# Rescheduling the WKV step across engines: numerator scanned in place, logarithm moved to another buffer, K-transpose copy moved to the scalar engine, residual and norm work reordered

A Trainium2 kernel in raw Bass, reviewed for correctness before it was run.

## The reference

~~~python
import numpy as np
import jax
import jax.numpy as jnp
def _softmax(x, axis=-1):
    return jax.nn.softmax(x, axis=axis)
def _gelu(x):
    return jax.nn.gelu(x, approximate=True)
def _silu(x):
    return jax.nn.silu(x)
def _sigmoid(x):
    return jax.nn.sigmoid(x)
def _layernorm(x, axis=-1, eps=1e-05):
    m = jnp.mean(x, axis=axis, keepdims=True)
    v = jnp.var(x, axis=axis, keepdims=True)
    return (x - m) / jnp.sqrt(v + eps)
def _scatter_add(tgt, idx, src, axis=0):
    return tgt.at[idx].add(src)
def _segment_sum(src, seg, n):
    return jax.ops.segment_sum(src, seg, n)
kernel_name = 'mk_decoder_postln_d1_seqx_r4_5f543e'
def setup_inputs(seed: int=0):
    np.random.seed(seed)
    _w = jnp.asarray
    def _rec_inputs():
        import jax
        import jax.numpy as jnp
        _rk = jax.random.key(seed)
        x = 0.0001212 + 1 * jax.random.normal(jax.random.fold_in(_rk, 1), (4, 512, 512), jnp.float32)
        _lenS = 512 - jax.random.randint(jax.random.fold_in(_rk, 7), (4,), 0, max(1, 512 // 4) + 1, jnp.int32)
        _lenS2 = 512 - jax.random.randint(jax.random.fold_in(_rk, 8), (4,), 0, max(1, 512 // 4) + 1, jnp.int32)
        _ctx_2048P = jax.random.normal(jax.random.fold_in(_rk, 11), (4, 16, 512), jnp.float32)
        _ctx_2048c = jax.random.dirichlet(jax.random.fold_in(_rk, 511), 0.3 * jnp.ones((16,), jnp.float32), (4, 512))
        _ctx_2048t = jnp.einsum('bsk,bkd->bsd', _ctx_2048c, _ctx_2048P)
        _ctx_2048t = _ctx_2048t * jax.lax.rsqrt(jnp.mean(jnp.square(_ctx_2048t)) + 1e-12) * 0.953939
        ctx_2048 = 0.000173663 + 1.0001 * (_ctx_2048t + 0.3 * jax.random.normal(jax.random.fold_in(_rk, 611), (4, 512, 512), jnp.float32))
        return (x, ctx_2048)
    x, ctx_2048 = _rec_inputs()
    def _L0_attn_setup():
        import jax, jax.numpy as jnp
        import numpy as np
        import math
        EPS = 1e-05
        N_HEAD = 16
        def act_quant(x):
            scale = 127.0 / jnp.clip(jnp.max(jnp.abs(x), axis=-1, keepdims=True), EPS)
            q = jnp.clip(jnp.round(x * scale), -128.0, 127.0) / scale
            return x + jax.lax.stop_gradient(q - x)
        def bit_linear(x, W):
            s = jnp.clip(jnp.mean(jnp.abs(W)), EPS)
            Wq = jnp.clip(jnp.round(W / s), -1.0, 1.0) * s
            Wq = W + jax.lax.stop_gradient(Wq - W)
            return x @ Wq.T
        key = jax.random.key(seed)
        ks = jax.random.split(key, 5)
        B, T, C = (2, 512, 512)
        x = jax.random.normal(ks[0], (B, T, C), dtype=jnp.float32)
        std = 1.0 / math.sqrt(C)
        Wq = jax.random.normal(ks[1], (C, C), dtype=jnp.float32) * std
        Wk = jax.random.normal(ks[2], (C, C), dtype=jnp.float32) * std
        Wv = jax.random.normal(ks[3], (C, C), dtype=jnp.float32) * std
        Wp = jax.random.normal(ks[4], (C, C), dtype=jnp.float32) * std
        return {'x': x, 'Wq': Wq, 'Wk': Wk, 'Wv': Wv, 'Wp': Wp}
    _L0_attn_all = _L0_attn_setup()
    _L0_attn_in = {k: v for k, v in _L0_attn_all.items() if k in ('Wq', 'Wk', 'Wv', 'Wp')}
    del _L0_attn_all
    def _L0_xattn_setup():
        import jax, jax.numpy as jnp
        import numpy as np
        B_DIM, T_DIM, C_DIM = (16, 256, 512)
        def _wkv(w, u, k, v):
            Bn, Tn, Cn = k.shape
            NEG_INF = jnp.float32(-1e+38)
            def step(carry, kv_t):
                p, q, o = carry
                kt, vt = kv_t
                no = jnp.maximum(o, u + kt)
                A = jnp.exp(o - no)
                E = jnp.exp(u + kt - no)
                y = (A * p + E * vt) / (A * q + E)
                no2 = jnp.maximum(w + o, kt)
                A2 = jnp.exp(w + o - no2)
                E2 = jnp.exp(kt - no2)
                return ((A2 * p + E2 * vt, A2 * q + E2, no2), y)
            init = (jnp.zeros((Bn, Cn), k.dtype), jnp.zeros((Bn, Cn), k.dtype), jnp.full((Bn, Cn), NEG_INF, k.dtype))
            kT = jnp.moveaxis(k, 1, 0)
            vT = jnp.moveaxis(v, 1, 0)
            _, yT = jax.lax.scan(step, init, (kT, vT))
            return jnp.moveaxis(yT, 0, 1)
        key = jax.random.key(seed)
        k1, k2, k3, k4 = jax.random.split(key, 4)
        w = -jnp.exp(jax.random.normal(k1, (C_DIM,), jnp.float32))
        u = jax.random.normal(k2, (C_DIM,), jnp.float32)
        k = jax.random.normal(k3, (B_DIM, T_DIM, C_DIM), jnp.float32)
        v = jax.random.normal(k4, (B_DIM, T_DIM, C_DIM), jnp.float32)
        return {'B': B_DIM, 'T': T_DIM, 'C': C_DIM, 'w': w, 'u': u, 'k': k, 'v': v}
    _L0_xattn_all = _L0_xattn_setup()
    _L0_xattn_in = {k: v for k, v in _L0_xattn_all.items() if k in ('w', 'u')}
    del _L0_xattn_all
    def _L0_ffn_setup():
        import jax, jax.numpy as jnp
        import numpy as np
        HIDDEN = 512
        INTER = 1408
        B, S = (2, 512)
        def _ternary(key, shape):
            return jax.random.randint(key, shape, -1, 2).astype(jnp.float32)
        key = jax.random.key(seed)
        ks = jax.random.split(key, 7)
        x = jax.random.normal(ks[0], (B, S, HIDDEN), dtype=jnp.float32)
        gate_w = _ternary(ks[1], (INTER, HIDDEN))
        up_w = _ternary(ks[2], (INTER, HIDDEN))
        down_w = _ternary(ks[3], (HIDDEN, INTER))
        gate_s = jax.random.uniform(ks[4], (INTER,), minval=0.01, maxval=0.1, dtype=jnp.float32)
        up_s = jax.random.uniform(ks[5], (INTER,), minval=0.01, maxval=0.1, dtype=jnp.float32)
        down_s = jax.random.uniform(ks[6], (HIDDEN,), minval=0.01, maxval=0.1, dtype=jnp.float32)
        return {'x': x, 'gate_w': gate_w, 'up_w': up_w, 'down_w': down_w, 'gate_s': gate_s, 'up_s': up_s, 'down_s': down_s}
    _L0_ffn_all = _L0_ffn_setup()
    _L0_ffn_in = {k: v for k, v in _L0_ffn_all.items() if k in ('gate_w', 'up_w', 'down_w', 'gate_s', 'up_s', 'down_s')}
    del _L0_ffn_all
    return {'x': x, 'ctx_2048': ctx_2048, 'L0_attn_Wq': _L0_attn_in['Wq'], 'L0_attn_Wk': _L0_attn_in['Wk'], 'L0_attn_Wv': _L0_attn_in['Wv'], 'L0_attn_Wp': _L0_attn_in['Wp'], 'L0_xattn_w': _L0_xattn_in['w'], 'L0_xattn_u': _L0_xattn_in['u'], 'L0_ffn_gate_w': _L0_ffn_in['gate_w'], 'L0_ffn_up_w': _L0_ffn_in['up_w'], 'L0_ffn_down_w': _L0_ffn_in['down_w'], 'L0_ffn_gate_s': _L0_ffn_in['gate_s'], 'L0_ffn_up_s': _L0_ffn_in['up_s'], 'L0_ffn_down_s': _L0_ffn_in['down_s']}
def reference(x, ctx_2048, L0_attn_Wq, L0_attn_Wk, L0_attn_Wv, L0_attn_Wp, L0_xattn_w, L0_xattn_u, L0_ffn_gate_w, L0_ffn_up_w, L0_ffn_down_w, L0_ffn_gate_s, L0_ffn_up_s, L0_ffn_down_s):
    import jax
    import jax.numpy as jnp
    def _L0_attn_ref(x, Wq, Wk, Wv, Wp):
        import jax, jax.numpy as jnp
        import numpy as np
        import math
        EPS = 1e-05
        N_HEAD = 16
        def act_quant(x):
            scale = 127.0 / jnp.clip(jnp.max(jnp.abs(x), axis=-1, keepdims=True), EPS)
            q = jnp.clip(jnp.round(x * scale), -128.0, 127.0) / scale
            return x + jax.lax.stop_gradient(q - x)
        def bit_linear(x, W):
            s = jnp.clip(jnp.mean(jnp.abs(W)), EPS)
            Wq = jnp.clip(jnp.round(W / s), -1.0, 1.0) * s
            Wq = W + jax.lax.stop_gradient(Wq - W)
            return x @ Wq.T
        B, T, C = x.shape
        H = N_HEAD
        D = C // H
        xq = act_quant(x)
        def heads(t):
            return t.reshape(B, T, H, D).transpose(0, 2, 1, 3)
        q = act_quant(heads(bit_linear(xq, Wq)))
        k = act_quant(heads(bit_linear(xq, Wk)))
        v = act_quant(heads(bit_linear(xq, Wv)))
        scores = jnp.einsum('bhtd,bhsd->bhts', q, k) * (1.0 / math.sqrt(D))
        w = act_quant(jax.nn.softmax(scores, axis=-1))
        y = act_quant(jnp.einsum('bhts,bhsd->bhtd', w, v))
        y = y.transpose(0, 2, 1, 3).reshape(B, T, C)
        y = act_quant(bit_linear(y, Wp))
        return y
    def _L0_xattn_ref(B, T, C, w, u, k, v):
        import jax, jax.numpy as jnp
        import numpy as np
        B_DIM, T_DIM, C_DIM = (16, 256, 512)
        def _wkv(w, u, k, v):
            Bn, Tn, Cn = k.shape
            NEG_INF = jnp.float32(-1e+38)
            def step(carry, kv_t):
                p, q, o = carry
                kt, vt = kv_t
                no = jnp.maximum(o, u + kt)
                A = jnp.exp(o - no)
                E = jnp.exp(u + kt - no)
                y = (A * p + E * vt) / (A * q + E)
                no2 = jnp.maximum(w + o, kt)
                A2 = jnp.exp(w + o - no2)
                E2 = jnp.exp(kt - no2)
                return ((A2 * p + E2 * vt, A2 * q + E2, no2), y)
            init = (jnp.zeros((Bn, Cn), k.dtype), jnp.zeros((Bn, Cn), k.dtype), jnp.full((Bn, Cn), NEG_INF, k.dtype))
            kT = jnp.moveaxis(k, 1, 0)
            vT = jnp.moveaxis(v, 1, 0)
            _, yT = jax.lax.scan(step, init, (kT, vT))
            return jnp.moveaxis(yT, 0, 1)
        return _wkv(w, u, k, v)
    def _L0_ffn_ref(x, gate_w, up_w, down_w, gate_s, up_s, down_s):
        import jax, jax.numpy as jnp
        import numpy as np
        HIDDEN = 512
        INTER = 1408
        B, S = (2, 512)
        def _ternary(key, shape):
            return jax.random.randint(key, shape, -1, 2).astype(jnp.float32)
        b, s, h = x.shape
        xf = x.reshape(b * s, h)
        g = jnp.einsum('th,ih->ti', xf, gate_w) * gate_s
        u = jnp.einsum('th,ih->ti', xf, up_w) * up_s
        hdn = jax.nn.silu(g) * u
        out = jnp.einsum('ti,hi->th', hdn, down_w) * down_s
        return out.reshape(b, s, -1)
    x = _layernorm(x + _L0_attn_ref(x, L0_attn_Wq, L0_attn_Wk, L0_attn_Wv, L0_attn_Wp), axis=-1)
    x = _layernorm(x + _L0_xattn_ref(4, 512, 512, L0_xattn_w, L0_xattn_u, x, ctx_2048), axis=-1)
    x = _layernorm(x + _L0_ffn_ref(x, L0_ffn_gate_w, L0_ffn_up_w, L0_ffn_down_w, L0_ffn_gate_s, L0_ffn_up_s, L0_ffn_down_s), axis=-1)
    return x
_drawn_inputs = setup_inputs
def setup_inputs(seed=0):
    import zlib
    import numpy as np
    out = dict(_drawn_inputs(seed))
    spreads = {}
    factors = {'L0_attn_Wq': 3.775, 'L0_attn_Wk': 3.478}
    for name, (base, spread) in spreads.items():
        noise = np.random.default_rng([zlib.crc32(name.encode()), seed]).standard_normal(out[name].shape)
        drawn = base * np.exp(spread * noise) if base else spread * noise
        out[name] = jnp.asarray(drawn.astype(out[name].dtype))
    for name, factor in factors.items():
        out[name] = (out[name] * factor).astype(out[name].dtype)
    return out
~~~

## The kernel before

This version passed the check below.

Parts that the change does not touch are left out, as marked.

~~~python
from contextlib import ExitStack
from math import sqrt
import concourse.bass as bass
from concourse import mybir
F32 = mybir.dt.float32
F16 = mybir.dt.float16
ACT = mybir.ActivationFunctionType
ALU = mybir.AluOpType
AX = mybir.AxisListType
P = 128
B, T, C = 4, 512, 512
H, HD = 16, 32
INTER = 1408
NT = T // P
NC = C // P
NI = INTER // P
PAIRS = H // 2
UNITS = NT * H
T_LAG, V_LAG = 4, 6
QMAX = 127.0
EPS = 1e-5
ROUND = 1.5 * 2.0 ** 23
ROUND16 = 1024.0
KV_RANGE = 32.0
Y_RANGE = 256.0
X_RANGE = 1024.0
Q, K, V = 0, 1, 2
PROJECT_STEPS = 12
def due(value):
    return not isinstance(value, int) or value > 0
def decoder_layer(nc, x, ctxT, wT, decay, bonus, gateT, upT, downT, gate_s, up_s, down_s, out):
    with ExitStack() as stack:
        def sb(name, shape, dt=F32):
            return stack.enter_context(nc.sbuf_tensor(name, shape, dt))
        def sem(name):
            return stack.enter_context(nc.semaphore(name))
# ... lines 37 to 95 left out
        w_int = wide[:, 2:4, :].bitcast(F16).rearrange("p a (s c) -> p (a s) c", s=2)
        wT_int = wide[:, 4, :].bitcast(F16).rearrange("p (s c) -> p s c", s=2)
        kv_val = arena[:, 10:12, :].rearrange("p k c -> p (k c)")
        q_int = arena[:, 8:10, :].bitcast(F16)
        k_pair = sb("k_pair", [P, 2, H, 2, HD], F16)
        v_pair = sb("v_pair", [P, NT, H, 2, HD], F16)
        kT = sb("kT", [P, PAIRS, T], F16)
        qT_even = sb("qT_even", [P, PAIRS, T], F16)
        qT_odd = sb("qT_odd", [P, PAIRS, T], F16)
        sc = sb("sc", [P, UNITS])
        neg_max = sb("neg_max", [P, 4])
        exp_bias = sb("exp_bias", [P, 4])
        e_sum = sb("e_sum", [P, UNITS])
        y_scale, y_max, y_real, y_inv, y_quant, y_rel = (
            sb(name, [P, H]) for name in ("y_scale", "y_max", "y_real", "y_inv", "y_quant", "y_rel"))
        y_top, y_topinv, z_step, z_max, z_real, z_inv, z_quant, z_deq = (
            sb(name, [P, 1]) for name in ("y_top", "y_topinv", "z_step", "z_max", "z_real", "z_inv", "z_quant", "z_deq"))
        y_scaled, y_norm, z_shift = (arena[:, i, :] for i in range(3))
        y_pair = arena[:, 3, :].bitcast(F16)
        yT_pair = arena[:, 4, :].bitcast(F16)
        stats, mean_var, var_eps, rstd = ([sb(f"{name}{i}", [P, 2, n]) for i in range(2)]
                                          for name, n in (("stats", 6), ("mean_var", 2), ("var_eps", 1), ("rstd", 1)))
        e_past, e_now, ev_now = (arena[:, NC * i:NC * (i + 1), :] for i in range(3))
        ev_past, scan_p = wide[:, 0:NC, :], wide[:, NC:, :]
        scan_q = rows
        vT = sb("vT", [P, NC, T])
        x2_pair = q_int
        x2T = sb("x2T", [P, 2 * NC, T], F16)
        o_tile = sb("o_tile", [P, 2, T])
        silu, hidden = o_tile[:, 0, :], o_tile[:, 1, :]
        below = o_tile[:].rearrange("p k c -> p (k c)").bitcast(F16)
        w_abs = x2T[:].rearrange("p (s k) c -> p s (k c)", s=2)
        hT = sb("hT", [P, NI, 2, T], F16)
        banks = [stack.enter_context(nc.psum_tensor(f"bank{i}", [P, C], F32)) for i in range(2)]
        score_bank = stack.enter_context(nc.psum_tensor("score_bank", [P, 4, C], F32))
        turn_bank = stack.enter_context(nc.psum_tensor("turn_bank", [P, 2, C], F32))
        turn16 = turn_bank[:, :, :].bitcast(F16)
        FG, FU = banks
        pool_passed = sem("pool_passed")
# ... lines 135 to 229 left out
        NW = 4
        def staged(m):
            return stage[:, m % 3, :].rearrange("p (k c) -> p k c", c=C)
        SLICES_A = NT + 2
# ... lines 234 to 263 left out
        def _(pool):
# ... lines 265 to 271 left out
            g.memset(qT_odd[:], 0.0).then_inc(zero_rows, 1)
            pool.wait_ge(zero_rows, 1)
            g.affine_select(out=ident16[:], in_=ident16[:], compare_op=ALU.not_equal, fill=1.0, base=0,
                            pattern=[[-1, P]], channel_multiplier=1)
            g.affine_select(out=ident32[:], in_=ident32[:], compare_op=ALU.not_equal, fill=1.0, base=0,
                            pattern=[[-1, P]], channel_multiplier=1).then_inc(constants, 1)
            def reduce_gu():
                pool.wait_ge(gu_ready, 1)
                g.partition_all_reduce(gu_all[:], gu_max[:], P, bass.bass_isa.ReduceOp.max).then_inc(gu_all_ready, 1)
            def round_x(b, t):
                n = b * NT + t
                pool.wait_ge(x_shifted, n + 1)
                if due(n - 1):
                    pool.wait_ge(xT_done, n - 1)
                apart(pool, pool_passed)
                g.tensor_scalar(x_int[:, t % 2, :], x_shift[:, t % 2, :], -ROUND, 1.0, ALU.add,
                                ALU.mult).then_inc(x_rounded, 1)
            def attention_inputs(b):
                round_x(b, 0)
                pool.wait_ge(gx_ready, b + 1)
                apart(pool, pool_passed)
                g.partition_all_reduce(gx_all[:], gx[:], P, bass.bass_isa.ReduceOp.max).then_inc(gx_all_ready, 1)
                round_x(b, 1)
                for step in range(NT + 2):
# ... lines 296 to 299 left out
                    if step < NT:
                        t = step
                        n = b * NT + t
                        pool.wait_ge(qkv_shifted, n + 1)
                        if due(n - 1):
                            pool.wait_ge(qT_done, n - 1)
                        apart(pool, pool_passed)
                        g.tensor_scalar(q_int[:, t % 2, :].rearrange("p (h s d) -> p h s d", s=2, d=HD),
                                        scaled[:, t % 2, 0:C].rearrange("p (h d) -> p h d", d=HD).unsqueeze(2).to_broadcast([P, H, 2, HD]),
                                        -ROUND, 1.0, ALU.add, ALU.mult).then_inc(q_ready, 1)
                        pool.wait_ge(kv_high_ready, b * NT + t + 1)
                        for w, pair in enumerate((k_pair[:, t % 2], v_pair[:, t])):
                            last = g.tensor_tensor(pair[:, :, 1, :], kv_val[:, w * C:(w + 1) * C].rearrange("p (h d) -> p h d", d=HD),
# ... lines 313 to 315 left out
            def unit(b, i):
                k = ring(i)
                pool.wait_ge(exp_done, number(b, i) + 1)
                if due(turn_number(b, i) - 3):
                    pool.wait_ge(turned, turn_number(b, i) - 3)
                apart(pool, pool_passed)
                g.tensor_scalar(w_int[:, k % 4, :], e_row[:, k % 2, :], QMAX, ROUND16, ALU.mult,
                                ALU.add).then_inc(weights_rounded, 1)
            def row_bias(b, i):
                k = ring(i)
                pool.wait_ge(max_done, number(b, i) + 1)
                g.tensor_tensor(exp_bias[:, k % 4:k % 4 + 1], neg_max[:, k % 4:k % 4 + 1], sc[:, bass.ds(unit_index(i), 1)],
                                ALU.mult).then_inc(bias_done, 1)
# ... lines 329 to 334 left out
            def attention(b):
# ... lines 336 to 349 left out
                root(0, b * 2 * NT + 2, 0)
                ffn_slice(b - 1, SLICES_A + 2)
                add_x(b, 3)
                ffn_slice(b - 1, SLICES_A + 3)
                root(0, b * 2 * NT + 3, 1)
                ffn_slice(b - 1, SLICES_A + 4)
            def project(b, t, step):
                n = b * NT + t
                if isinstance(t, int) and t < 0:
                    return
                if step == 12:
                    pool.wait_ge(y_high_ready, n + 1)
                    g.tensor_tensor(y_pair[:, C:], y_norm, y_pair[:, 0:C], ALU.subtract).then_inc(y_pair_ready, 1)
            def add_x(b, t):
                pool.wait_ge(z_val_ready, b * NT + t + 1)
                g.tensor_tensor(x1_rows[:, t, :], x1_rows[:, t, :], x_in[:, t, :], ALU.add).then_inc(x1_sum_ready, 1)
            def root(which, n, t):
                pool.wait_ge(var_ready[which], n + 1)
                g.tensor_tensor(rstd[which][:, t % 2, :], var_eps[which][:, t % 2, :], minus_half[:],
                                ALU.pow).then_inc(rstd_ready[which], 1)
            def weigh_values(b, c):
                n = b * NC + c
                pool.wait_ge(e_past_ready, n + 1)
                g.tensor_tensor(ev_past[:, c, :], e_past[:, c, :], vT[:, c, :], ALU.mult).then_inc(ev_past_ready, 1)
                pool.wait_ge(e_now_ready, n + 1)
                g.tensor_tensor(ev_now[:, c, :], e_now[:, c, :], vT[:, c, :], ALU.mult).then_inc(ev_now_ready, 1)
            def check_denominator(b, c):
                pool.wait_ge(first_reciprocal, b * NC + c + 1)
                g.tensor_tensor(e_now[:, c, 1:], scan_q[:, c, 0:T - 1], e_past[:, c, 1:],
                                ALU.mult).then_inc(reciprocal_checked, 1)
            def x2_low(b, t):
                pool.wait_ge(x2_high_ready, b * NT + t + 1)
                g.tensor_tensor(x2_pair[:, t % 2, C:], x2_rows[:, t, :], x2_pair[:, t % 2, 0:C],
                                ALU.subtract).then_inc(x2_pair_ready, 1)
            def second_root(b, t):
                root(0, b * 2 * NT + NT + t, t)
            def wkv(b):
                pool.wait_ge(ctx_loaded, (b + 1) * 16)
                for c in range(NC):
                    weigh_values(b, c)
                add_residual(b - 1, 0)
                check_denominator(b, 0)
                check_denominator(b, 1)
                third_root(b - 1, 0)
                add_residual(b - 1, 1)
                check_denominator(b, 2)
                third_root(b - 1, 1)
                check_denominator(b, 3)
                add_residual(b - 1, 2)
                second_root(b, 0)
                second_root(b, 1)
                third_root(b - 1, 2)
                x2_low(b, 0)
                x2_low(b, 1)
                add_residual(b - 1, 3)
                second_root(b, 2)
                second_root(b, 3)
                x2_low(b, 2)
                third_root(b - 1, 3)
                x2_low(b, 3)
            def ffn_slice(b, k):
                if isinstance(b, int) and b < 0:
                    return
                pool.wait_ge(hidden_high_ready, b * NI + k + 1)
                g.tensor_tensor(hT[:, k, 1, :], hidden, hT[:, k, 0, :], ALU.subtract).then_inc(hidden_pair_ready, 1)
            def add_residual(b, t):
                if isinstance(b, int) and b < 0:
                    return
                pool.wait_ge(down_read, b * NT + t + 1)
                g.tensor_tensor(o_tile[:, t % 2, :], o_tile[:, t % 2, :], x2_rows[:, t, :], ALU.add).then_inc(out_summed, 1)
            def third_root(b, t):
                if isinstance(b, int) and b < 0:
                    return
                root(1, b * NT + t, t)
            pool.wait_ge(w_loaded[V], 16)
            for (src, dst), loaded in zip(ffn_weights, ffn_loaded):
                g.dma_start(dst[:], src).then_inc(loaded, 16)
# ... lines 427 to 440 left out
        def _(act):
# ... lines 442 to 452 left out
            def shift_x(b, t):
# ... lines 454 to 458 left out
                a.activation(x_shift[:, t % 2, :], x_in[:, t, :], ACT.Identity,
                             scale=xs[:, t:t + 1], bias=round_bias[:]).then_inc(x_shifted, 1)
            def copy_xT(b, t):
                n = b * NT + t
                act.wait_ge(xT_done, n + 1)
                if due(n - 1):
                    act.wait_ge(qkv_done, n - 1)
                a.copy(xT[:, t % 2, :], turn16[:, 0, 0:NC * P]).then_inc(xT_copied, 1)
            def attention_inputs(b):
                shift_x(b, 0)
                shift_x(b, 1)
                copy_xT(b, 0)
                for step in range(NT + 2):
                    if step + 1 < NT:
                        copy_xT(b, step + 1)
                    if step + 2 < NT:
                        shift_x(b, step + 2)
                    if step >= 2:
                        t = step - 2
                        act.wait_ge(qT_done, b * NT + t + 1)
                        a.copy(qT_even[0:P // 2, :, t * P:(t + 1) * P],
                               turn16[0:P // 2, 1, :].rearrange("p (j q) -> p j q", q=P))
                        a.copy(qT_odd[P // 2:, :, t * P:(t + 1) * P],
                               turn16[P // 2:, 1, :].rearrange("p (j q) -> p j q", q=P)).then_inc(qT_copied, 1)
                    if step:
                        hidden_high(b - 1, step - 1)
                    silu_gate(b - 1, step)
                    if step < NT:
                        t = step
                        n = b * NT + t
                        act.wait_ge(scaled_done, n + 1)
                        a.activation(scaled[:, t % 2, :], scaled[:, t % 2, :], ACT.Identity,
                                     bias=round_bias[:]).then_inc(qkv_shifted, 1)
                        act.wait_ge(kv_val_ready, n + 1)
                        if due(n - 1):
                            act.wait_ge(kT_done, n - 1)
                        for w, pair in enumerate((k_pair[:, t % 2], v_pair[:, t])):
                            last = a.copy(pair[:, :, 0, :], kv_val[:, w * C:(w + 1) * C].rearrange("p (h d) -> p h d", d=HD))
                        last.then_inc(kv_high_ready, 1)
                    if isinstance(b, int) and step == NT - 1:
                        sum_weight(NW - 1)
                        act.wait_ge(small_loaded, 80)
                        a.activation(exp_dec[:], dec[:], ACT.Exp).then_inc(decay_exp, 1)
                hidden_high(b - 1, SLICES_A - 1)
            def unit(b, i):
# ... lines 504 to 508 left out
                a.activation(e_row[:, k % 2, :], score_bank[:, k % 4, :], ACT.Exp, bias=exp_bias[:, k % 4:k % 4 + 1],
                             scale=sc[:, at], accum_out=e_sum[:, at]).then_inc(exp_done, 1)
            def copy_y(b, i):
                act.wait_ge(turned, turn_number(b, i) + 3)
# ... lines 513 to 546 left out
            def project(b, t, step):
# ... lines 548 to 554 left out
                if step == 11:
                    act.wait_ge(y_norm_ready, n + 1)
                    a.copy(y_pair[:, 0:C], y_norm).then_inc(y_high_ready, 1)
                if step == 15:
                    act.wait_ge(yT_done, n + 1)
                    a.copy(yT_pair, turned_y.bitcast(F16)).then_inc(yT_copied, 1)
                if step == 21:
                    act.wait_ge(z_quant_ready, n + 1)
                    a.activation(z_shift, product, ACT.Identity, scale=z_quant[:], bias=round_bias[:]).then_inc(z_shifted, 1)
            def wkv(b):
                for c in range(NC):
                    act.wait_ge(x1T_done, b * NC + c + 1)
                    a.activation(e_past[:, c, :], score_bank[:, c, :], ACT.Exp, bias=bon_past[:, c:c + 1]).then_inc(e_past_ready, 1)
                    a.activation(e_now[:, c, :], score_bank[:, c, :], ACT.Exp, bias=bon_now[:, c:c + 1]).then_inc(e_now_ready, 1)
                for c in range(NC):
                    act.wait_ge(denominator_ready, b * NC + c + 1)
                    act.wait_ge(ev_now_ready, b * NC + c + 1)
                    a.activation(e_now[:, c, 1:], scan_q[:, c, 0:T - 1], ACT.Ln).then_inc(log_ready, 1)
                for c in range(NC):
                    act.wait_ge(log_ready, b * NC + c + 1)
                    a.activation(e_past[:, c, 1:], e_now[:, c, 1:], ACT.Exp, scale=-1.0).then_inc(first_reciprocal, 1)
                store(b - 1, 0)
                store(b - 1, 1)
                for t in range(NT + 1):
                    if t < NT:
                        n = b * NT + t
                        act.wait_ge(x2_ready, n + 1)
                        if due(n - 1):
                            act.wait_ge(x2T_done, n - 1)
                        a.copy(x2_pair[:, t % 2, 0:C], x2_rows[:, t, :]).then_inc(x2_high_ready, 1)
                        if t == 2:
                            store(b - 1, 2)
                    if t:
                        act.wait_ge(x2T_done, b * NT + t)
                        a.copy(x2T[:, :, (t - 1) * P:t * P],
                               score_bank[:, t - 1, :].bitcast(F16).rearrange("p (g q) -> p g q", q=P)).then_inc(x2T_copied, 1)
                store(b - 1, NT - 1)
# ... lines 592 to 596 left out
            def silu_gate(b, k):
                if isinstance(b, int) and b < 0:
                    return
                act.wait_ge(gate_done, b * NI + k + 1)
                if k:
                    act.wait_ge(hidden_ready, b * NI + k)
                if k == 0:
                    for stored in out_stored:
                        act.wait_ge(stored, b * (NT // 2) * 16 + 1)
                a.activation(silu, FG[:], ACT.Silu, scale=gs_n[:, k:k + 1]).then_inc(silu_done, 1)
            def hidden_high(b, k):
                if isinstance(b, int) and b < 0:
                    return
                act.wait_ge(hidden_ready, b * NI + k + 1)
                a.copy(hT[:, k, 0, :], hidden).then_inc(hidden_high_ready, 1)
            attention_inputs(0)
            attention(0)
# ... lines 614 to 628 left out
        def _(pe):
# ... lines 630 to 638 left out
            def attention_inputs(b):
# ... lines 640 to 645 left out
                for step in range(NT + 2):
# ... lines 647 to 661 left out
                    if step >= 2:
# ... lines 663 to 667 left out
                        else:
                            pe.wait_ge(kT_copied, n)
                        for j in range(PAIRS):
                            last = te.transpose(turn16[:, 0, j * P:(j + 1) * P],
                                                k_pair[:, t % 2, 2 * j:2 * j + 2].rearrange("p h s d -> p (h s d)"), ident16[:])
                        last.then_inc(kT_done, 1)
                        pe.wait_ge(q_ready, n + 1)
                        if due(n):
# ... lines 676 to 682 left out
            def turn_x(b, t):
# ... lines 684 to 687 left out
                if t == 0 and due(b * NT):
                    pe.wait_ge(kT_copied, b * NT)
                for c in range(NC):
                    last = te.transpose(turn16[:, 0, c * P:(c + 1) * P], x_int[:, t % 2, c * P:(c + 1) * P], ident16[:])
# ... lines 692 to 727 left out
            def attention(b):
                pe.wait_ge(kT_copied, (b + 1) * NT)
                pe.wait_ge(qT_copied, (b + 1) * NT)
                pe.wait_ge(scaled_done, (b + 1) * NT)
# ... lines 732 to 780 left out
                    last = te.transpose(score_bank[:, c, t * P:(t + 1) * P], x1_rows[:, t, c * P:(c + 1) * P], ident32[:])
                    if t == NT - 1:
                        last.then_inc(x1T_done, 1)
            def turn_wkv(b, t):
                if t < 2:
                    pe.wait_ge(z_shifted, (b + 1) * NT)
                else:
                    pe.wait_ge(x2_summed, b * NT + t - 1)
                for c in range(NC):
                    last = te.transpose(turn_bank[:, t % 2, c * P:(c + 1) * P], vT[:, c, t * P:(t + 1) * P], ident32[:])
                last.then_inc(wkvT_done, 1)
            def wkv(b):
                for t in range(NT - 1):
                    ffn_slice(b - 1, NI + t)
                pe.wait_ge(wkv_chunk_ready, (b + 1) * NC)
                turn_wkv(b, 0)
                turn_wkv(b, 1)
                ffn_slice(b - 1, NI + NT - 1)
                turn_wkv(b, 2)
                turn_wkv(b, 3)
                for t in range(NT):
                    n = b * NT + t
                    pe.wait_ge(x2_pair_ready, n + 1)
                    pe.wait_ge(e_now_ready, (b + 1) * NC)
                    bank = score_bank[:, t, :].bitcast(F16)
                    for g in range(2 * NC):
                        last = te.transpose(bank[:, g * P:(g + 1) * P], x2_pair[:, t % 2, g * P:(g + 1) * P], ident16[:])
                    last.then_inc(x2T_done, 1)
            def ffn_slice(b, k):
                if isinstance(b, int) and b < 0:
                    return
                if k < NI:
                    n = b * NI + k
                    if k == 0:
                        pe.wait_ge(x2T_copied, (b + 1) * NT)
                        for loaded in ffn_loaded:
                            pe.wait_ge(loaded, 16)
                    for bank, weights, done, free in ((FG, gT, gate_done, silu_done), (FU, uT, up_done, hidden_ready)):
                        if k:
                            if due(n):
                                pe.wait_ge(free, n)
                        for g in range(2 * NC):
                            last = te.matmul(bank[:], weights[:, g % NC, k * P:(k + 1) * P], x2T[:, g, :],
                                             start=(g == 0), stop=(g == 2 * NC - 1))
                        last.then_inc(done, 1)
                else:
                    t = k - NI
                    if t == 0:
                        pe.wait_ge(hidden_pair_ready, (b + 1) * NI)
                        pe.wait_ge(hidden_ready, (b + 1) * NI)
                        pe.wait_ge(silu_done, (b + 1) * NI)
                    if t >= 2:
                        if due(b * NT + t - 1):
# ... lines 834 to 849 left out
        def _(dve):
# ... lines 851 to 890 left out
            def attention_inputs(b):
                dve.wait_ge(x_loaded, (b + 1) * 16)
                for tiles in (slice(0, 1), slice(1, NT)):
                    chain.done(v.tensor_reduce(xm[:, tiles], x_in[:, tiles, :], AX.X, ALU.max, apply_absolute_value=True))
                    chain.done(v.tensor_scalar(xm[:, tiles], xm[:, tiles], EPS, None, ALU.max))
                    chain.done(v.reciprocal(xr[:, tiles], xm[:, tiles]))
                    v.tensor_scalar(xs[:, tiles], xr[:, tiles], QMAX, None, ALU.mult).then_inc(x_scale_ready, 1)
                v.tensor_reduce(gx[:], xm[:], AX.X, ALU.max).then_inc(gx_ready, 1)
                if isinstance(b, int):
                    quantise_qkv_weights()
                for w in (Q, K, V):
                    last = v.tensor_scalar(fw[:, w, :], xm[:], s127[:, w:w + 1], None, ALU.mult)
                chain.done(last)
                dve.wait_ge(gx_all_ready, b + 1)
                chain.done(v.reciprocal(gx_inv[:], gx_all[:]))
                v.tensor_scalar(kv_norm[:, 0:1], kv_unit[:, K:K + 1], gx_inv[:], None, ALU.mult)
                v.tensor_scalar(kv_norm[:, 1:2], kv_unit[:, V:V + 1], gx_inv[:], None, ALU.mult)
                v.tensor_scalar(c_score[:], gx_all[:], s_score[:], None, ALU.mult)
                chain.done(v.tensor_scalar(c_value[:], gx_all[:], s_value[:], None, ALU.mult))
                for step in range(NT + 2):
                    if step:
                        ffn_slice(b - 1, step - 1)
                    if step < NT:
                        scale_qkv(b, step)
                    if step >= 2:
                        t = step - 2
                        dve.wait_ge(kT_done, b * NT + t + 1)
                        v.tensor_copy(kT[:, :, t * P:(t + 1) * P],
                                      turn16[:, 0, :].rearrange("p (j q) -> p j q", q=P)).then_inc(kT_copied, 1)
                    if step < NT:
                        quantise_qkv(b, step)
                    if isinstance(b, int) and step == NT - 1:
                        quantise_projection()
                ffn_slice(b - 1, SLICES_A - 1)
            def scale_qkv(b, t):
                n = b * NT + t
                dve.wait_ge(qkv_done, n + 1)
                raw = score_bank[:, qkv_banks(t), :].rearrange("p w (h d) -> p (w h) d", d=HD)
                step_of = fw[:, :, t:t + 1].to_broadcast([P, 3, H])
                chain.done(v.tensor_reduce(raw_max[:], raw, AX.X, ALU.max, apply_absolute_value=True))
                chain.done(v.tensor_tensor(real_max[:].rearrange("p (w h) -> p w h", h=H),
                                           raw_max[:].rearrange("p (w h) -> p w h", h=H), step_of, ALU.mult))
                chain.done(v.tensor_scalar(real_max[:], real_max[:], EPS, None, ALU.max))
                chain.done(v.reciprocal(inv_max[:], real_max[:]))
                chain.done(v.scalar_tensor_tensor(out=q_scale[:].rearrange("p (w h) -> p w h", h=H),
                                                  in0=inv_max[:].rearrange("p (w h) -> p w h", h=H), scalar=QMAX,
                                                  in1=step_of, op0=ALU.mult, op1=ALU.mult))
                v.tensor_tensor(scaled[:, t % 2, :].rearrange("p (g d) -> p g d", d=HD), raw,
                                q_scale[:].unsqueeze(2).to_broadcast([P, 3 * H, HD]), ALU.mult).then_inc(scaled_done, 1)
                v.tensor_scalar(sc[:, t * H:(t + 1) * H], real_max[:, 0:H], c_score[:], None, ALU.mult)
                v.tensor_scalar(kv_step[:, 0:H], real_max[:, H:2 * H], kv_norm[:, 0:1], None, ALU.mult)
# ... lines 942 to 957 left out
            def unturn(b, i):
                r = ring(i) % 2
                dve.wait_ge(turned, turn_number(b, i) + 1)
                v.tensor_scalar(wT_int[:, r, :], turn16[:, r, 0:T], -ROUND16, None, ALU.add).then_inc(turned_copied, 1)
            def slot(b, i):
                row_max(b, i)
# ... lines 964 to 969 left out
            def attention(b):
# ... lines 971 to 986 left out
                measure_x1(b, 0)
                ffn_slice(b - 1, SLICES_A)
                project(b, NT - 1, 10.5)
                measure_x1(b, 1)
                normalise_x1(b, 0)
                ffn_slice(b - 1, SLICES_A + 1)
                normalise_x1(b, 1)
                measure_x1(b, 2)
                ffn_slice(b - 1, SLICES_A + 2)
                normalise_x1(b, 2)
                project(b, NT - 1, 20)
                project(b, NT - 1, 20.5)
                ffn_slice(b - 1, SLICES_A + 3)
                project(b, NT - 1, 22)
                measure_x1(b, 3)
                normalise_x1(b, 3)
                ffn_slice(b - 1, SLICES_A + 4)
            def measure_x1(b, t):
                dve.wait_ge(x1_sum_ready, b * NT + t + 1)
                measure(0, t, x1_rows[:, t, :], EPS, 1.0)
            def normalise_x1(b, t):
                normalise(0, b * 2 * NT + t, t, x1_rows[:, t, :], x1_rows[:, t, :], x1_ready)
            def project(b, t, step):
                if isinstance(t, int) and t < 0:
                    return
                n = b * NT + t
# ... lines 1013 to 1062 left out
            def measure(which, t, src, eps, factor):
                r = t % 2
                chain.done(v.bn_stats(stats[which][:, r, :], src))
                apart(dve, dve_passed)
                chain.done(v.bn_aggr(mean_var[which][:, r, :], stats[which][:, r, :]))
                v.tensor_scalar(var_eps[which][:, r, :], mean_var[which][:, r, 1:2], eps, factor, ALU.add,
                                ALU.mult).then_inc(var_ready[which], 1)
# ... lines 1070 to 1073 left out
                                ALU.mult).then_inc(signal, 1)
            def denominator(b, c):
                n = b * NC + c
                dve.wait_ge(e_past_ready, n + 1)
                chain.done(v.tensor_tensor_scan(scan_q[:, c, :], exp_dec[:, c:c + 1].to_broadcast([P, T]), e_past[:, c, :], 0.0,
                                                ALU.mult, ALU.add))
                dve.wait_ge(e_now_ready, n + 1)
                v.tensor_tensor(scan_q[:, c, 0:T - 1], scan_q[:, c, 0:T - 1], e_now[:, c, 1:],
                                ALU.add).then_inc(denominator_ready, 1)
            def numerator(b, c):
                n = b * NC + c
                dve.wait_ge(ev_past_ready, n + 1)
                if c >= 2:
                    dve.wait_ge(numerator_ready, n - 1)
                chain.done(v.tensor_tensor_scan(scan_p[:, c % 2, :], exp_dec[:, c:c + 1].to_broadcast([P, T]), ev_past[:, c, :],
                                                0.0, ALU.mult, ALU.add))
                dve.wait_ge(ev_now_ready, n + 1)
                v.tensor_tensor(ev_now[:, c, 1:], scan_p[:, c % 2, 0:T - 1], ev_now[:, c, 1:],
                                ALU.add).then_inc(numerator_ready, 1)
            def divide(b, c):
                n = b * NC + c
                dve.wait_ge(numerator_ready, n + 1)
                dve.wait_ge(first_reciprocal, n + 1)
                v.scalar_tensor_tensor(out=ev_now[:, c, 1:], in0=ev_now[:, c, 1:], scalar=-1.0,
                                       in1=e_past[:, c, 1:], op0=ALU.mult, op1=ALU.mult).then_inc(divided, 1)
            def complete(b, c):
                n = b * NC + c
                dve.wait_ge(divided, n + 1)
                dve.wait_ge(reciprocal_checked, n + 1)
                v.scalar_tensor_tensor(out=vT[:, c, 1:], in0=e_now[:, c, 1:], scalar=-2.0, in1=ev_now[:, c, 1:],
                                       op0=ALU.add, op1=ALU.mult).then_inc(wkv_chunk_ready, 1)
            def add_wkv(b, t):
                if not isinstance(b, int):
                    dve.wait_ge(out_summed, (b - 1) * NT + t + 1)
                dve.wait_ge(wkvT_done, b * NT + t + 1)
                v.tensor_tensor(x2_rows[:, t, :], x1_rows[:, t, :], turn_bank[:, t % 2, :], ALU.add).then_inc(x2_summed, 1)
            def measure_x2(b, t):
                dve.wait_ge(x2_summed, b * NT + t + 1)
                measure(0, t, x2_rows[:, t, :], EPS, X_RANGE ** -2)
            def normalise_x2(b, t):
                normalise(0, b * 2 * NT + NT + t, t, x2_rows[:, t, :], x2_rows[:, t, :], x2_ready)
            def wkv(b):
# ... lines 1116 to 1118 left out
                numerator(b, 1)
                scale_down(b - 1, 0)
                numerator(b, 2)
                numerator(b, 3)
                scale_down(b - 1, 1)
                third_measure(b - 1, 0)
                divide(b, 0)
                divide(b, 1)
                third_normalise(b - 1, 0)
                complete(b, 0)
                complete(b, 1)
                divide(b, 2)
                divide(b, 3)
                third_measure(b - 1, 1)
                complete(b, 2)
                complete(b, 3)
                third_normalise(b - 1, 1)
                scale_down(b - 1, 2)
                add_wkv(b, 0)
                add_wkv(b, 1)
                measure_x2(b, 0)
                measure_x2(b, 1)
                third_measure(b - 1, 2)
                normalise_x2(b, 0)
                normalise_x2(b, 1)
                third_normalise(b - 1, 2)
                add_wkv(b, 2)
                scale_down(b - 1, 3)
                measure_x2(b, 2)
                add_wkv(b, 3)
                normalise_x2(b, 2)
                measure_x2(b, 3)
                third_measure(b - 1, 3)
                normalise_x2(b, 3)
                third_normalise(b - 1, 3)
            def ffn_slice(b, k):
                if isinstance(b, int) and b < 0:
                    return
                n = b * NI + k
                dve.wait_ge(up_done, n + 1)
                dve.wait_ge(silu_done, n + 1)
                if k:
                    dve.wait_ge(hidden_pair_ready, n)
                v.scalar_tensor_tensor(out=hidden, in0=FU[:], scalar=us_n[:, k:k + 1], in1=silu,
                                       op0=ALU.mult, op1=ALU.mult).then_inc(hidden_ready, 1)
            def scale_down(b, t):
                if isinstance(b, int) and b < 0:
                    return
# ... lines 1167 to 1169 left out
                v.tensor_tensor(o_tile[:, t % 2, :], (FG, FU)[t % 2][:], ds[:], ALU.mult).then_inc(down_read, 1)
            def third_measure(b, t):
                if isinstance(b, int) and b < 0:
                    return
                dve.wait_ge(out_summed, b * NT + t + 1)
                measure(1, t, o_tile[:, t % 2, :], EPS * X_RANGE ** 2, 1.0)
            def third_normalise(b, t):
                if isinstance(b, int) and b < 0:
                    return
# ... lines 1179 to 1199 left out
class Chain:
# ... lines 1201 to 1209 left out
    def wait(self):
        self.engine.wait_ge(self.semaphore, self.passed())
    def done(self, instruction):
        self.step(instruction)
        self.wait()
# ... lines 1215 to 1229 left out
def kernel(**inputs):
# ... lines 1231 to 1251 left out
    aps = [nc.dram_tensor(n, v.shape, F32, kind="ExternalInput").ap() for n, v in arrays.items()]
    out = nc.dram_tensor("out", (B, T, C), F32, kind="ExternalOutput").ap()
# ... lines 1254 to 1256 left out
~~~

## The change

The change shortens the critical path of the WKV phase and evens out engine load. Pool weighs all the past terms before the current ones, so the logarithm can start once `e_past` has been used. The logarithm and reciprocal now live in `e_past`, and the numerator scan runs in place, which drops `scan_p`. The K-transpose copy moves from the vector engine to the scalar engine, and the previous batch's down projection, residual and third norm are reordered around the second norm.

~~~diff
--- before.py
+++ after.py
@@ -115,9 +115,9 @@
         yT_pair = arena[:, 4, :].bitcast(F16)
         stats, mean_var, var_eps, rstd = ([sb(f"{name}{i}", [P, 2, n]) for i in range(2)]
                                           for name, n in (("stats", 6), ("mean_var", 2), ("var_eps", 1), ("rstd", 1)))
         e_past, e_now, ev_now = (arena[:, NC * i:NC * (i + 1), :] for i in range(3))
-        ev_past, scan_p = wide[:, 0:NC, :], wide[:, NC:, :]
+        ev_past = wide[:, 0:NC, :]
         scan_q = rows
         vT = sb("vT", [P, NC, T])
         x2_pair = q_int
         x2T = sb("x2T", [P, 2 * NC, T], F16)
@@ -366,13 +366,13 @@
             def root(which, n, t):
                 pool.wait_ge(var_ready[which], n + 1)
                 g.tensor_tensor(rstd[which][:, t % 2, :], var_eps[which][:, t % 2, :], minus_half[:],
                                 ALU.pow).then_inc(rstd_ready[which], 1)
-            def weigh_values(b, c):
-                n = b * NC + c
-                pool.wait_ge(e_past_ready, n + 1)
+            def weigh_past(b, c):
+                pool.wait_ge(e_past_ready, b * NC + c + 1)
                 g.tensor_tensor(ev_past[:, c, :], e_past[:, c, :], vT[:, c, :], ALU.mult).then_inc(ev_past_ready, 1)
-                pool.wait_ge(e_now_ready, n + 1)
+            def weigh_now(b, c):
+                pool.wait_ge(e_now_ready, b * NC + c + 1)
                 g.tensor_tensor(ev_now[:, c, :], e_now[:, c, :], vT[:, c, :], ALU.mult).then_inc(ev_now_ready, 1)
             def check_denominator(b, c):
                 pool.wait_ge(first_reciprocal, b * NC + c + 1)
                 g.tensor_tensor(e_now[:, c, 1:], scan_q[:, c, 0:T - 1], e_past[:, c, 1:],
@@ -385,9 +385,11 @@
                 root(0, b * 2 * NT + NT + t, t)
             def wkv(b):
                 pool.wait_ge(ctx_loaded, (b + 1) * 16)
                 for c in range(NC):
-                    weigh_values(b, c)
+                    weigh_past(b, c)
+                for c in range(NC):
+                    weigh_now(b, c)
                 add_residual(b - 1, 0)
                 check_denominator(b, 0)
                 check_denominator(b, 1)
                 third_root(b - 1, 0)
@@ -397,14 +399,14 @@
                 check_denominator(b, 3)
                 add_residual(b - 1, 2)
                 second_root(b, 0)
                 second_root(b, 1)
-                third_root(b - 1, 2)
+                add_residual(b - 1, 3)
                 x2_low(b, 0)
                 x2_low(b, 1)
-                add_residual(b - 1, 3)
                 second_root(b, 2)
                 second_root(b, 3)
+                third_root(b - 1, 2)
                 x2_low(b, 2)
                 third_root(b - 1, 3)
                 x2_low(b, 3)
             def ffn_slice(b, k):
@@ -474,8 +476,10 @@
                     if step + 2 < NT:
                         shift_x(b, step + 2)
                     if step >= 2:
                         t = step - 2
+                        act.wait_ge(kT_done, b * NT + t + 1)
+                        a.copy(kT[:, :, t * P:(t + 1) * P], turn16[:, 0, :].rearrange("p (j q) -> p j q", q=P)).then_inc(kT_copied, 1)
                         act.wait_ge(qT_done, b * NT + t + 1)
                         a.copy(qT_even[0:P // 2, :, t * P:(t + 1) * P],
                                turn16[0:P // 2, 1, :].rearrange("p (j q) -> p j q", q=P))
                         a.copy(qT_odd[P // 2:, :, t * P:(t + 1) * P],
@@ -567,13 +571,13 @@
                     a.activation(e_past[:, c, :], score_bank[:, c, :], ACT.Exp, bias=bon_past[:, c:c + 1]).then_inc(e_past_ready, 1)
                     a.activation(e_now[:, c, :], score_bank[:, c, :], ACT.Exp, bias=bon_now[:, c:c + 1]).then_inc(e_now_ready, 1)
                 for c in range(NC):
                     act.wait_ge(denominator_ready, b * NC + c + 1)
-                    act.wait_ge(ev_now_ready, b * NC + c + 1)
-                    a.activation(e_now[:, c, 1:], scan_q[:, c, 0:T - 1], ACT.Ln).then_inc(log_ready, 1)
+                    act.wait_ge(ev_past_ready, b * NC + c + 1)
+                    a.activation(e_past[:, c, 1:], scan_q[:, c, 0:T - 1], ACT.Ln).then_inc(log_ready, 1)
                 for c in range(NC):
                     act.wait_ge(log_ready, b * NC + c + 1)
-                    a.activation(e_past[:, c, 1:], e_now[:, c, 1:], ACT.Exp, scale=-1.0).then_inc(first_reciprocal, 1)
+                    a.activation(e_past[:, c, 1:], e_past[:, c, 1:], ACT.Exp, scale=-1.0).then_inc(first_reciprocal, 1)
                 store(b - 1, 0)
                 store(b - 1, 1)
                 for t in range(NT + 1):
                     if t < NT:
@@ -789,14 +793,13 @@
                 for c in range(NC):
                     last = te.transpose(turn_bank[:, t % 2, c * P:(c + 1) * P], vT[:, c, t * P:(t + 1) * P], ident32[:])
                 last.then_inc(wkvT_done, 1)
             def wkv(b):
-                for t in range(NT - 1):
+                for t in range(NT):
                     ffn_slice(b - 1, NI + t)
                 pe.wait_ge(wkv_chunk_ready, (b + 1) * NC)
                 turn_wkv(b, 0)
                 turn_wkv(b, 1)
-                ffn_slice(b - 1, NI + NT - 1)
                 turn_wkv(b, 2)
                 turn_wkv(b, 3)
                 for t in range(NT):
                     n = b * NT + t
@@ -911,13 +914,8 @@
                     if step:
                         ffn_slice(b - 1, step - 1)
                     if step < NT:
                         scale_qkv(b, step)
-                    if step >= 2:
-                        t = step - 2
-                        dve.wait_ge(kT_done, b * NT + t + 1)
-                        v.tensor_copy(kT[:, :, t * P:(t + 1) * P],
-                                      turn16[:, 0, :].rearrange("p (j q) -> p j q", q=P)).then_inc(kT_copied, 1)
                     if step < NT:
                         quantise_qkv(b, step)
                     if isinstance(b, int) and step == NT - 1:
                         quantise_projection()
@@ -995,10 +993,10 @@
                 ffn_slice(b - 1, SLICES_A + 2)
                 normalise_x1(b, 2)
                 project(b, NT - 1, 20)
                 project(b, NT - 1, 20.5)
+                project(b, NT - 1, 22)
                 ffn_slice(b - 1, SLICES_A + 3)
-                project(b, NT - 1, 22)
                 measure_x1(b, 3)
                 normalise_x1(b, 3)
                 ffn_slice(b - 1, SLICES_A + 4)
             def measure_x1(b, t):
@@ -1082,14 +1080,12 @@
                                 ALU.add).then_inc(denominator_ready, 1)
             def numerator(b, c):
                 n = b * NC + c
                 dve.wait_ge(ev_past_ready, n + 1)
-                if c >= 2:
-                    dve.wait_ge(numerator_ready, n - 1)
-                chain.done(v.tensor_tensor_scan(scan_p[:, c % 2, :], exp_dec[:, c:c + 1].to_broadcast([P, T]), ev_past[:, c, :],
+                chain.done(v.tensor_tensor_scan(ev_past[:, c, :], exp_dec[:, c:c + 1].to_broadcast([P, T]), ev_past[:, c, :],
                                                 0.0, ALU.mult, ALU.add))
                 dve.wait_ge(ev_now_ready, n + 1)
-                v.tensor_tensor(ev_now[:, c, 1:], scan_p[:, c % 2, 0:T - 1], ev_now[:, c, 1:],
+                v.tensor_tensor(ev_now[:, c, 1:], ev_past[:, c, 0:T - 1], ev_now[:, c, 1:],
                                 ALU.add).then_inc(numerator_ready, 1)
             def divide(b, c):
                 n = b * NC + c
                 dve.wait_ge(numerator_ready, n + 1)
@@ -1137,20 +1133,20 @@
                 add_wkv(b, 0)
                 add_wkv(b, 1)
                 measure_x2(b, 0)
                 measure_x2(b, 1)
-                third_measure(b - 1, 2)
+                scale_down(b - 1, 3)
+                add_wkv(b, 2)
                 normalise_x2(b, 0)
                 normalise_x2(b, 1)
-                third_normalise(b - 1, 2)
-                add_wkv(b, 2)
-                scale_down(b - 1, 3)
                 measure_x2(b, 2)
                 add_wkv(b, 3)
+                measure_x2(b, 3)
+                third_measure(b - 1, 2)
                 normalise_x2(b, 2)
-                measure_x2(b, 3)
+                normalise_x2(b, 3)
+                third_normalise(b - 1, 2)
                 third_measure(b - 1, 3)
-                normalise_x2(b, 3)
                 third_normalise(b - 1, 3)
             def ffn_slice(b, k):
                 if isinstance(b, int) and b < 0:
                     return
~~~

## The check

The check is the build for the chip, then a run in the instruction-level simulator with its race detector on. The run must end, and the outputs must be finite and agree with the reference within bounds. The ways it can end:

A. it passes
B. a data race: two accesses to the same memory (SBUF, PSUM or DRAM) that nothing orders, a PSUM bank conflict among them
C. a semaphore race: a wait that different increments can meet, or an increment or clear that is not ordered with a wait and can change what the wait sees
D. deadlock or hang: instructions wait on each other for ever, whether the build finds the cycle, the simulator stops, or the run times out
E. NaN or inf turns up in an output or on the way
F. wrong values: finite, but they differ from the reference by more than the check allows
G. a read of memory that was never written or still holds another tile's data, or an access out of bounds
H. the build refuses the kernel: no space, an operand or instruction that the hardware rules do not allow, or a check of the builder such as low-precision accumulation
I. the chip stops the program with an error

## The review, before the run

**In-place numerator.** Pool writes `ev_past[:, c, :]`. DVE waits `ev_past_ready` n+1, scans it onto itself with identical patterns, and `chain.done` covers the following read. The old `scan_p` ring wait can go because no ring remains. Later users of `wide` follow DVE's next batch or `exp_done`. Safe.

**`e_past` as log and reciprocal buffer.** Its earlier readers are the DVE scan (before `denominator_ready`) and Pool `weigh_past` (`ev_past_ready`). The `Ln` waits for both. The in-place `Exp` waits `log_ready`. `divide` and `check_denominator` wait `first_reciprocal`. Columns `1:` line up with `scan_q` `0:T-1`, and the arithmetic is unchanged.

**`e_now`, the least trusted place.** `check_denominator` writes `e_now[:, c, 1:]`, which `weigh_now` read earlier.
- Previously Act's `Ln` waited `ev_now_ready`, so `first_reciprocal` covered that read. Now `first_reciprocal` implies only `ev_past_ready` and `denominator_ready`.
- For b ≥ 1, `add_residual(b - 1, 0)` waits `down_read`. `scale_down(b-1,0)` follows `numerator(b,1)`, which waited `ev_now_ready` ≥ 4b+2, so chunks 0 and 1 are covered. `add_residual(b-1,1)` follows `numerator(b,3)` in the same way and covers chunks 2 and 3.
- For b = 0 `add_residual` returns at once, so only Pool's program order separates the read from the write.
- Both instructions are on one FIFO engine and touch the same partitions, so each Q7 core finishes its share of the read before its share of the write. This is write-after-read, not the read-after-write that the Trainium skill's VectorE page measures as stale.
- A detector that demands a semaphore even here would report it. No shown line settles that.
- DVE's own read of `e_now` is covered by `denominator_ready`.

**`kT` copy on Act.**
- PE signals `kT_done` before `qT_done` in the same step, and Act already waited for `qT_done` there, so the extra wait cannot add a cycle.
- `kT_copied` has one incrementer, four per batch, and PE's waits `n`, `b * NT` and `(b + 1) * NT` still count correctly.
- `turn16[:, 0, :]` is 1024 fp16, one bank. Act reads it while PE may write only the other bank.
- The values are copied fp16 to fp16, like the `qT` copies.

**Order in `wkv`, b ≥ 1.**
- `scale_down(b-1,3)` needs PE's fourth down slice, which waits `down_read` for tile 1, issued earlier on DVE. It also needs the store of tile 1, which Act issues before its x2 loop.
- `add_wkv(b,3)` needs `add_residual(b-1,3)`. Pool reaches it after second roots 0 and 1, whose measures precede it on DVE.
- `third_root(b-1,2)` follows second roots 2 and 3, matching `measure_x2` 2 and 3 and then `third_measure` 2.
- Act's `store(b-1,2)` comes after its x2 copy for tile 2, so Pool's `x2_low(b,2)` is not blocked by it. No cycle found.

**Two-slot statistics.** `measure_x2` 2 and 3 reuse slots 0 and 1 only after `normalise_x2` 0 and 1. The third-norm slots are used after `third_normalise` 0 and 1. The `var_ready` order matches Pool's root order for both sets.

**PSUM.** FU is rewritten only after `down_read` ≥ 4(b-1)+2. The next gate slice follows `x2T_copied`, which follows `scale_down(b-1,3)` through DVE order. `turn_wkv` still waits `z_shifted` or `x2_summed`.

**Projection step 22 before slice SLICES_A+3.** This is safe if Act's step 21 does not sit behind `hidden_high` of that slice. Act's tail is not shown. Pool already places `add_x(b, 3)` before that slice, which agrees with the new order. A small deadlock risk remains.

**Numerics and build.** No new shape or dtype, and no tensor is added.

Chances: A 52, B 34, C 2, D 6, E 1, F 2, G 1, H 2, I 0.

Forecast: A

## The result

The version failed with a data race.

~~~text
RaceCondition: Single-core race (core 0)
WRITE(arena) without proper synchronization with prior op READ(arena) which is Pool instruction #184, but this WRITE is only synchronized with Pool instructions through #183.
Prior Instruction I-575 :  PL TensorTensor wait:S[e_now_ready]>=1 out=[dt.float32@arena_set+4096:[[6144, 128], [1, 512]]] in=[dt.float32@arena_set+2048:[[6144, 128], [1, 512]], dt.float32@vT_set:[[2048, 128], [1, 512]]] op=AluOpType.mult  update:S[ev_now_ready]++1
Current Instruction I-583 :  PL TensorTensor wait:S[first_reciprocal]>=1 out=[dt.float32@arena_set+2049:[[6144, 128], [1, 511]]] in=[dt.float32@rows_set:[[2048, 128], [1, 511]], dt.float32@arena_set+1:[[6144, 128], [1, 511]]] op=AluOpType.mult  update:S[reciprocal_checked]++1
~~~

## The repair

A later version passed the same check. Against the failing version:

~~~diff
--- before.py
+++ after.py
@@ -369,18 +369,19 @@
                                 ALU.pow).then_inc(rstd_ready[which], 1)
             def weigh_past(b, c):
                 pool.wait_ge(e_past_ready, b * NC + c + 1)
                 g.tensor_tensor(ev_past[:, c, :], e_past[:, c, :], vT[:, c, :], ALU.mult).then_inc(ev_past_ready, 1)
             def weigh_now(b, c):
                 pool.wait_ge(e_now_ready, b * NC + c + 1)
                 g.tensor_tensor(ev_now[:, c, :], e_now[:, c, :], vT[:, c, :], ALU.mult).then_inc(ev_now_ready, 1)
             def check_denominator(b, c):
                 pool.wait_ge(first_reciprocal, b * NC + c + 1)
+                pool.wait_ge(ev_now_ready, b * NC + c + 1)
                 g.tensor_tensor(e_now[:, c, 1:], scan_q[:, c, 0:T - 1], e_past[:, c, 1:],
                                 ALU.mult).then_inc(reciprocal_checked, 1)
             def x2_low(b, t):
                 pool.wait_ge(x2_high_ready, b * NT + t + 1)
                 g.tensor_tensor(x2_pair[:, t % 2, C:], x2_rows[:, t, :], x2_pair[:, t % 2, 0:C],
                                 ALU.subtract).then_inc(x2_pair_ready, 1)
             def second_root(b, t):
                 root(0, b * 2 * NT + NT + t, t)
             def wkv(b):
~~~

## Why

**The accesses.** `e_past`, `e_now` and `ev_now` are `arena` rows 0 to 3, 4 to 7 and 8 to 11, each 512 floats. The prior instruction reads `arena_set+2048` (row 4, `e_now` chunk 0) and writes `arena_set+4096` (row 8, `ev_now` chunk 0). It waits for `e_now_ready` ≥ 1, so it is `weigh_now(0, 0)`. The current one writes `arena_set+2049`, 511 wide, and waits for `first_reciprocal` ≥ 1, so it is `check_denominator(0, 0)`. It overwrites `e_now[:, 0, 1:]`, which the first one reads. Both run on Pool.

**What used to order them.** Act's logarithm had `act.wait_ge(ev_now_ready, b * NC + c + 1)`, because it wrote `e_now` itself. All four logarithms come before the first reciprocal in Act's order. So `first_reciprocal` ≥ 1 implied `ev_now_ready` ≥ 4. Pool's wait on `first_reciprocal` therefore carried back the completion of its own weighing.

**What the change did.** The logarithm now writes `e_past`, and its wait became `act.wait_ge(ev_past_ready, b * NC + c + 1)`. That is right for Act's own write. However, `check_denominator` still writes `e_now`, and its path back to `weigh_now` through `first_reciprocal` is gone. In batch 0, of Pool's weighing products, `first_reciprocal` ≥ 1 now covers only the past ones, `ev_past_ready` ≥ 4.

**The message's numbers.** Pool now issues four `weigh_past`, then four `weigh_now`. If they are numbered in a row, `weigh_past(0, 3)` is #183 and `weigh_now(0, 0)` is #184. That gives exactly "synchronized with Pool instructions through #183" against a read in #184. The names also fit: I-575 plus three more wait-and-multiply pairs, then one wait, gives I-583.

`add_residual(b - 1, 0)` stands between the two loops and the check. With b = 0 it returns before its wait, so it adds no ordering.

The split of `weigh_values` also matters. In the old interleaved order, the completion of the fourth past product would have come after the now products of chunks 0 to 2, and only chunk 3 would have been exposed. That variant was not run.

**The repair.** One line is added: `pool.wait_ge(ev_now_ready, b * NC + c + 1)` in `check_denominator`. `ev_now_ready` is raised by `weigh_now` on completion, so at count b·NC + c + 1 the read of chunk c has finished. This is a real ordering for every chunk and batch, not just a silenced check. It cannot deadlock, since the increment comes from earlier instructions in the same queue. It does not give up the early logarithm.

The in-place numerator scan, the `kT` copy on Act, the PE slice order, the DVE reordering and projection step 22 are unchanged between the failing and the passing version, so they are not the fault.

**Not settled.** The run reports only the first pair. By the same counting, chunks 1 to 3 of batch 0 are exposed too; not run. For later batches `add_residual` waits on `down_read`, which follows the numerators on DVE and appears to cover the reads; no run tests that without the added wait.

## On a chip

Nothing shown measures harm on a chip, and damage looks unlikely. By the Trainium skill's GPSIMD Engine Reference, each Q7 core starts the next Pool instruction only after its own share of the current one, and the stale reads it reports concern a core reading what a different core wrote; here both instructions cover the same partitions. That is an inference for this write-after-read, so the checker may be the only one to object.

## The review in hindsight

The review found the exact place. It said that `first_reciprocal` now "implies only `ev_past_ready` and `denominator_ready`", that `add_residual` returns for b = 0, and that a detector demanding a semaphore "would report it". It gave B 34 and still forecast A.

What went wrong is the weight given to "Both instructions are on one FIFO engine and touch the same partitions", which is true, and then "No shown line settles that." The forecast let an argument about the chip stand in for the check's rule on same-engine order.

The code did hint at that rule. The diff removes `dve.wait_ge(numerator_ready, n - 1)` under `if c >= 2:`. With `scan_p[:, c % 2, :]` this was DVE waiting on its own earlier read before its own overwrite: a same-engine write-after-read guarded by a semaphore. The review mentions that wait only to say it could go.

Other lines in the passing version show same-engine waits as well: `pool.wait_ge(zero_rows, 1)` right after Pool's own memset, `act.wait_ge(log_ready, b * NC + c + 1)`, and `dve.wait_ge(divided, n + 1)`. All three guard reads after writes, so they are weaker evidence for this case. Together with the removed wait they suggested that program order on one engine might not satisfy the detector.

Its argument for b ≥ 1 agrees with the printed lines.

## What to carry to other kernels

When a wait is replaced because its instruction now writes another buffer, list every later instruction that relied on that wait through a chain of semaphores, including ones on the engine that first raised it. In this run the race detector did not take program order on Pool as ordering a write after an earlier read; a wait on the reader's completion semaphore covered it. Trace the first trip separately, since helpers that return early for the missing previous batch take their waits with them.
